# A change to a kernel

A Trainium2 kernel in raw Bass. Each change is traced through the code before it is run; then its result is given, and at the end why.

## The inputs

From the reference program:

~~~python
kernel_name = 'mk_gps_d1_gnn_r8_ec9a5a'
~~~

The reference program's inputs, by name, type and shape:

~~~text
x: float32 [6250, 256]
src: int32 [200000]
dst: int32 [200000]
edge_type_32: int32 [200000]
edge_weight1: float32 [200000, 1]
L0_gnn_bases: float32 [8, 256, 256]
L0_gnn_w_comp: float32 [32, 8]
L0_mix_Wq: float32 [256, 256]
L0_mix_Wk: float32 [256, 256]
L0_mix_Wv: float32 [256, 256]
L0_mix_Wm: float32 [256, 256]
L0_mix_W1: float32 [512, 512]
L0_mix_W2: float32 [512, 256]
L0_mix_g1: float32 [256]
L0_mix_b1: float32 [256]
L0_mix_g2: float32 [256]
L0_mix_b2: float32 [256]
L0_ffn_Wr: float32 [256, 8]
L0_ffn_br: float32 [8]
L0_ffn_W1: float32 [8, 256, 256]
L0_ffn_b1: float32 [8, 256]
L0_ffn_g1: float32 [8, 256]
L0_ffn_be1: float32 [8, 256]
L0_ffn_m1: float32 [8, 256]
L0_ffn_v1: float32 [8, 256]
L0_ffn_W2: float32 [8, 256, 256]
L0_ffn_b2: float32 [8, 256]
L0_ffn_g2: float32 [8, 256]
L0_ffn_be2: float32 [8, 256]
L0_ffn_m2: float32 [8, 256]
L0_ffn_v2: float32 [8, 256]
L0_ffn_Wo: float32 [8, 256, 256]
L0_ffn_bo: float32 [8, 256]
~~~

## The kernel

This version passes the check below. Parts that the changes do not touch are left out, as marked.

~~~python
import concourse.bass as bass
from concourse import mybir
from contextlib import ExitStack
F32 = mybir.dt.float32
F32R = mybir.dt.float32r
BF16 = mybir.dt.bfloat16
I32 = mybir.dt.int32
ALU = mybir.AluOpType
ACT = mybir.ActivationFunctionType
AX = mybir.AxisListType
P = 128
NODES, C = 6250, 256
EDGES = 200000
RELS, BASES = 32, 8
HEADS = 8
HD = C // HEADS
EXPERTS = 8
KH = C // P
TILES = -(-NODES // P)
LAST = NODES - (TILES - 1) * P
CHUNKS = -(-EDGES // P)
FULLC = EDGES // P
TAILE = EDGES - FULLC * P
CB = -(-CHUNKS // P)
CREST = CHUNKS - (CB - 1) * P
GN = P // BASES
GROUPS = -(-NODES // GN)
STEPS = CHUNKS + GROUPS - 1
SUP = 4
SUPERS = -(-TILES // SUP)
PADTILES = SUP * SUPERS
SGROUPS = SUP * P // GN
DUMP = SUPERS * SGROUPS
UN = 16
# ... lines 35 to 41 stand in the diff
PLAIN = 2
FIRST = M1_ITS + PLAIN + BLK
ITERS = FIRST + (SUPERS - 1) * BLK
SB = 16
SPAD = SB * P
EARLY = 8
# ... lines 48 to 59 left out
def gps_layer(nc, x, src, dst, etype, eweight, bases, w_comp, Wq, Wk, Wv, Wm, W1, W2, g1, b1, g2, b2,
              Wr, br, fW1, fb1, fg1, fbe1, fm1, fv1, fW2, fb2, fg2, fbe2, fm2, fv2, Wo, bo, out):
    ctx = ExitStack()
    with ctx:
        sems = {}
        def sem(name):
            if name not in sems:
                sems[name] = ctx.enter_context(nc.semaphore(name))
            return sems[name]
        place_of = {}
        def sb(name, shape, dt=F32):
            place_of[name] = -(-nc.sbuf_base // 32) * 32
            return ctx.enter_context(nc.sbuf_tensor(name, shape, dt))
        rec = nc.dram_tensor("edge_records", [CHUNKS, 4 * P], I32).ap()
        srt = nc.dram_tensor("sorted_edges", [CHUNKS * P, 4], I32).ap()
        gflat = nc.dram_tensor("step_groups", [SPAD, 1], I32).ap()
        relS = nc.dram_tensor("step_types", [SPAD, P], F32).ap()
        xnD = nc.dram_tensor("normed_nodes", [TILES * P, C], F32).ap()
# ... lines 78 to 84 stand in the diff
        ones = sb("ones", [P, P])
        iota16 = sb("iota16", [P, GN])
        relcol = sb("relcol", [P, 1])
# ... lines 88 to 94 stand in the diff
        headmask = sb("headmask", [P, 4])
# ... lines 96 to 98 left out
        br_s = sb("br_s", [P, EXPERTS])
# ... lines 100 to 105 stand in the diff
        wq_s = w_one[:, 0:EW].rearrange("p (k n) -> p k n", k=KH)
# ... lines 107 to 116 left out
        def carver(name, words):
            t = sb(name, [P, words])
            place = [0]
            def carve(n, at=None):
                a = place[0] if at is None else at
                place[0] = max(place[0], a + n)
                assert place[0] <= words, (name, place[0])
# ... lines 124 to 130 stand in the diff
        relb = carve(BATCH * P)
        relhot = carve(BATCH * P)
        t0 = (RING + ACCR) * C + 4 * BATCH * P
        table = carve(3 * SPAD).rearrange("p (f s) -> p f s", f=3)
        grow = carve(GROWS).bitcast(I32)
# ... lines 136 to 142 stand in the diff
        diag = carve(2 * P, RING * C + CB * P // 2).rearrange("p (u n) -> p u n", u=2)
# ... lines 144 to 154 stand in the diff
            over(n, [KH, SUP * P], "feed", (11 + i) * SUP * C)
            for i, n in enumerate(("x1t_high", "x1t_low", "h1_high", "h1_low")))
        one = [0]
        def m1_carve(words):
            at = one[0]
            one[0] += words
            return ffn(words, at)
        xt, xs, sst = (m1_carve(M1_PER * C).rearrange("p (j n) -> p j n", j=M1_PER) for _ in range(3))
        xnt, qst = (m1_carve(M1_PER * C).rearrange("p (j k n) -> p j k n", j=M1_PER, k=KH) for _ in range(2))
        hst = m1_carve(M1_PER * 2 * C).rearrange("p (j n) -> p j n", j=M1_PER)
        ek, rk, eq, rq, ksb = (m1_carve(C) for _ in range(5))
# ... lines 166 to 171 stand in the diff
            so[0] += words
            return ffn(words, at)
        s_dst = carve_s(CHUNKS).bitcast(I32)
# ... lines 175 to 189 left out
        so[0] = 11400
        bnrow = carve_s(10 * P)[0:2 * EXPERTS, :].rearrange("p (v n) -> p v n", v=10)
        bnt = carve_s(4 * P)[0:2 * EXPERTS, :].rearrange("p (v n) -> p v n", v=4)
# ... lines 193 to 204 stand in the diff
        gb1 = sb("gb1", [P, 2, KH])
# ... lines 206 to 225 left out
        tcol = sb("tcol", [P, CB])
        fgf = sb("fgf", [P, CB])
        cnt = sb("cnt", [P, SUPERS - 1])
# ... lines 229 to 240 stand in the diff
        def halves(ap):
            return ap.rearrange("p (k n) -> p k n", k=KH)
        PS = ctx.enter_context(nc.psum_tensor("PS", [P, 8 * 512], F32))
        def bank(n, a=0, b=512):
            return PS[:, n * 512 + a:n * 512 + b]
        B_ONE, B_MIX, B_L, B_O = 2, 3, 4, 6
        B_TURN, B_KV, B_Q, B_W, B_ACC = 3, 4, 5, 6, 7
        def slot(k):
            return (k % 4) * C
        def wait_apart(eng, name, value):
            eng.wait_ge(sem(name), value)
            eng.sem_inc(sem("passed"), 1)
        LEAD, DLEAD = 1, 16
# ... lines 254 to 261 left out
        def start_ahead(eng, who):
            for name in LED[who]:
# ... lines 264 to 270 stand in the diff
        class Chain:
            def __init__(self, eng, name):
                self.eng, self.name, self.base, self.n = eng, name, 0, 0
# ... lines 274 to 278 left out
            def need(self):
                self.eng.wait_ge(sem(self.name), self.base + self.n)
            def __call__(self, ins, apart=False):
                self.put(ins)
                if apart:
                    wait_apart(self.eng, self.name, self.base + self.n)
# ... lines 285 to 290 left out
        def _(sp):
# ... lines 292 to 311 left out
            sp.dma_start(rec[FULLC:CHUNKS, :].rearrange("a (f e) -> a f e", f=4)[:, :, TAILE:P],
                         padc[:, :].rearrange("a (f e) -> a f e", f=4)).then_inc(sem("rec_in"), 16)
            sp.wait_ge(sem("dve_const"), 6)
            zero = zrow[:, 0:C].unsqueeze(1)
# ... lines 316 to 323 stand in the diff
                    load_nodes(i, h)
            for n in range(2, len(LED_DMA)):
                dma_ahead(sp, LED_DMA[n], n)
            sp.wait_ge(sem("ln_st0"), DLEAD + 16 * LG)
# ... lines 328 to 353 left out
            with nc.allow_non_contiguous_dma(reason="one word per chunk"):
                sp.wait_ge(sem("dve_const"), 7)
                sp.dma_start(fdst[:, 0:CB - 1], rec[0:(CB - 1) * P, P:P + 1].rearrange(
                    "(j p) a -> p (j a)", p=P), allow_slow_non_contiguous=True).then_inc(sem("fdst_in"), 16)
                sp.dma_start(fdst[0:CREST, CB - 1:CB], rec[(CB - 1) * P:CHUNKS, P:P + 1]
                             ).then_inc(sem("fdst_in"), 16)
                sp.wait_ge(sem("gint_ready"), 1)
                sp.dma_start(gflat.rearrange("(j p) a -> p (j a)", p=P), gint[:, :],
                             allow_slow_non_contiguous=True).then_inc(sem("grow_in"), 16)
            sp.wait_ge(sem("grow_in"), 16)
            sp.dma_start(grow[:, 1:SPAD + 1], gflat.rearrange("s a -> a s").to_broadcast([P, SPAD])
                         ).then_inc(sem("grow_in"), 16)
            with sp.Fori(0, SB // 4) as i:
                for u in range(4):
                    sp.wait_ge(sem("fld_type"), 4 * i + u + 1)
                    sp.dma_start(relS[bass.ds((4 * i + u) * P, P), :], ifld[:, u, 2, :]
                                 ).then_inc(sem(f"rels_out{u}"), 16)
# ... lines 371 to 380 stand in the diff
            load_types(1)
            sp.wait_ge(sem("ln_st0"), DLEAD + 16 * (LG + 1))
            sp.wait_ge(sem("ln_st1"), DLEAD + 16 * LG)
            sp.sem_inc(sem("xn_ready"), 1)
            def load_m1(t, j, n=P):
                sp.dma_start(xt[:, j, :], xnD[bass.ds(t * P, P), :]).then_inc(sem(f"xt_in{j}"), 16)
                sp.dma_start(xs[0:n, j, :], x[bass.ds(t * P, n), :]).then_inc(sem(f"xt_in{j}"), 16)
# ... lines 388 to 402 stand in the diff
            def supers(s):
                sp.load(oregs, order[0:1, 0, bass.ds(s, 2)])
                return [sp.snap(r, min_val=0, max_val=SUPERS - 1) for r in oregs]
# ... lines 406 to 413 left out
            def load_shift(n, tile):
                wait_apart(sp, "m2_base", LEAD + n)
# ... lines 416 to 428 stand in the diff
                sp.dma_start(split_in[u][:, :, :, :, :].bitcast(F32).rearrange("p l a k n -> p l (a k n)"),
# ... lines 430 to 438 stand in the diff
                                     ).then_inc(sem("raw_in"), 16)
                    if k == 6:
                        next_types(it)
                    for j in range(ahead):
                        if k == 5 * j + 4:
                            wait_apart(sp, "m1_tp", M1_PER * it + j + 1)
                            wait_apart(sp, "m1_plus", LEAD + M1_PER * it + j + 1)
                            t = M1_PER * it + M1_PER + j
                            load_m1(t, j, P if ahead == M1_PER else LAST)
                    if k == UN - 2 and matrix:
                        wait_apart(sp, "m1_low", LEAD + it + 1)
# ... lines 450 to 458 stand in the diff
                        load_query(n + 1, nxt)
                    if half == 0 and k == 14:
                        load_shift(n, tile)
# ... lines 462 to 474 stand in the diff
                        load_expert(0 if fed is None else SUP * EXPERTS * fed + SUP * e, 0)
# ... lines 476 to 482 left out
                        load_hidden(n + 1, nxt)
# ... lines 484 to 490 stand in the diff
            sp.wait_ge(sem("grow_in"), 32)
            sp.wait_ge(sem("tables_ready"), 1)
            with sp.Fori(0, M1_ITS - 2) as i:
                m1_it(i, M1_PER, True)
# ... lines 495 to 509 stand in the diff
            M2_AT = M1_ITS + PLAIN
            for n in range(SUP):
                first, second = supers(0)
# ... lines 513 to 519 stand in the diff
            def block_supers(b):
                sp.load([creg], order[0:1, 0, bass.ds(b, 1)])
# ... lines 522 to 530 left out
            sup = sp.snap(creg, min_val=0, max_val=SUPERS - 1)
            for b in (SUPERS - 1, SUPERS):
                for e in range(EXPERTS):
                    if e < EXPERTS - 1:
                        load_expert(SUP * EXPERTS * (b - 1) + SUP * e, e + 1)
                    elif b < SUPERS:
# ... lines 537 to 556 stand in the diff
            for q in range(4):
                iota(relcol[32 * q:32 * q + 32, :], [[0, 1]], 1)
            pool.wait_ge(sem("dve_const"), 1)
            const(pool.affine_select(out=ident[:, :], in_=ident[:, :], compare_op=ALU.not_equal, fill=1.0, base=0,
                                     pattern=[[-1, P]], channel_multiplier=1))
            pool.wait_ge(sem("dve_const"), 8)
            const(pool.affine_select(out=rowmask[:, :], in_=rowmask[:, :], compare_op=ALU.is_gt, fill=0.0, base=NODES,
                                     pattern=[[-P, TILES]], channel_multiplier=-1))
            pool.wait_ge(sem("flag_ready"), 1)
            unsorted = pool.value_load(flag[0:1, 0:1], min_val=0, max_val=1)
            with pool.If(unsorted > 0):
                pool.iota(s_iota, [[1, SORTK]], base=0, channel_multiplier=0,
                          allow_small_or_imprecise_dtypes=True).then_inc(sem("s_const"), 1)
                pool.wait_ge(sem("s_lowone"), 1)
                pool.affine_select(out=s_low, in_=s_low, compare_op=ALU.is_gt, fill=0.0, base=0,
                                   pattern=[[1, P]], channel_multiplier=-1).then_inc(sem("s_const"), 1)
                with pool.Fori(0, CHUNKS) as i:
                    wait_apart(pool, "s_recs", i + 1)
                    pool.indirect_dma_start(out=srt, out_offset=bass.IndirectOffsetOnAxis(ap=s_idx, axis=0),
                                            in_=s_rec, in_offset=None).then_inc(sem("s_scat"), 16)
            pool.wait_ge(sem("rec_ready"), 1)
            with pool.Fori(0, SB // 4) as i:
                for u in range(4):
                    wait_apart(pool, "col_ready", 8 * i + 2 * u + 2)
                    pool.indirect_dma_start(out=irec[:, u, :], out_offset=None, in_=rec,
# ... lines 582 to 597 stand in the diff
            for q in range(4):
                act.wait_ge(sem("dve_const"), 3)
                act.dma_start(wblk[32 * q:32 * q + 32, BASES * q:BASES * (q + 1)], w_comp).then_inc(sem("w_in"), 16)
# ... lines 601 to 630 left out
                act.dma_start(rawD[n * EXPERTS:(n + 1) * EXPERTS, :, :], w).then_inc(sem("setup_out"), 16)
# ... lines 632 to 796 left out
        def _(dve):
            def tt(o, a, b, op):
                return dve.tensor_tensor(o, a, b, op)
# ... lines 800 to 867 left out
            with dve.If(unsorted > 0):
# ... lines 869 to 896 left out
                with dve.Fori(0, CHUNKS) as i:
# ... lines 898 to 901 left out
                    dve.wait_ge(sem("s_scat"), DLEAD + 16 * i)
# ... lines 903 to 908 left out
                for j in range(CB):
# ... lines 910 to 912 left out
                    to = s_blk[0:n, 1, :].rearrange("p (f e) -> p f e", f=4)
# ... lines 914 to 920 stand in the diff
            link(tt(tcol[:, :], fgrp[:, :], chunk_no[:, :], ALU.add))
            link(dve.memset(tcol[0:1, 0:1], float(4 * SPAD)))
            def each(t, n):
                return t.unsqueeze(2).to_broadcast([P, t.shape[-1], n])
# ... lines 925 to 931 stand in the diff
# ... lines 932 to 934 left out
# ... lines 935 to 941 stand in the diff
            link(tt(less, every(s_ord[:, :], SUPERS), each(s_ord[:, :], SUPERS), ALU.is_lt))
            link(dve.tensor_reduce(s_rk[:, :], less, AX.X, ALU.add))
# ... lines 944 to 970 left out
            dve.tensor_copy(gint[:, :], gbase[:, 0, 0:SB]).then_inc(sem("gint_ready"), 1)
# ... lines 972 to 985 left out
            with dve.Fori(0, SB // 4) as i:
                for u in range(4):
                    dve.wait_ge(sem(f"irec_in{u}"), 16 * (i + 1))
                    dve.wait_ge(sem(f"rels_out{u}"), DLEAD + 16 * i)
# ... lines 990 to 1000 left out
# ... lines 1001 to 1007 stand in the diff
                dve.wait_ge(sem("sel_ready"), LEAD + NB * it)
                dve.tensor_tensor(hot, table[:, 1, bass.ds(it * UN, UN)].unsqueeze(2).to_broadcast([P, UN, GN]),
                                  iota16[:, :].unsqueeze(1).to_broadcast([P, UN, GN]), ALU.is_equal
                                  ).then_inc(sem("hot_ready"), 1)
            def coefs(it):
                dve.wait_ge(sem("coef_mm"), LEAD + it + 1)
                dve.wait_ge(sem("sel_ready"), LEAD + NB * it)
                dve.tensor_tensor(coef.rearrange("p (q j) b -> p q j b", q=4),
                                  bank(B_ONE, 0, P).rearrange("p (j q b) -> p q j b", q=4, b=BASES),
                                  table[:, 2, bass.ds(it * UN, UN)].rearrange("p (q j) -> p q j", q=4).unsqueeze(3
                                  ).to_broadcast([P, 4, BATCH, BASES]), ALU.mult).then_inc(sem("coef_ready"), 1)
            def select(it, q, free):
# ... lines 1020 to 1022 left out
                s = slice(q * BATCH, (q + 1) * BATCH)
                dve.tensor_tensor(selm[:, q % 2, :, :, :],
# ... lines 1025 to 1033 stand in the diff
            dve.wait_ge(sem("table_cp"), LEAD + SB)
            for u in range(4):
                dve.wait_ge(sem(f"rels_out{u}"), DLEAD + 16 * (SB // 4))
# ... lines 1037 to 1044 stand in the diff
            dve.wait_ge(sem("tables_ready"), 1)
# ... lines 1046 to 1048 left out
            def pair(it, p):
                dve.wait_ge(sem("mm_done"), it * UN + 2 * p + 2 + RING)
                if p == 0:
# ... lines 1052 to 1066 stand in the diff
                    rel_hot(it + 1)
                if p == 3:
                    select(it, 3, s + 2 * BATCH + RING)
                if p == 5:
                    coefs(it + 1)
                    dst_hot(it + 1)
                if p == 6:
                    select(it + 1, 0, s + 3 * BATCH + RING)
                if p == 7:
                    select(it + 1, 1, s + 4 * BATCH + RING)
                    dve.wait_ge(sem("acc_done"), s + UN + ALEAD)
                    keeps(it + 1)
# ... lines 1079 to 1082 left out
            def m1_q(t, i, j):
                dve.wait_ge(sem("m1_qparts"), LEAD + 2 * t + 2)
                dve.wait_ge(sem(f"m1_out{j}"), DLEAD + 48 * i)
                dve.scalar_tensor_tensor(qst[:, j, :, :].rearrange("p k n -> p (k n)"), eq, 1.0, rq, ALU.min, ALU.add
                                         ).then_inc(sem("m1_q"), 1)
            def m1_plus(t, i, j):
                dve.wait_ge(sem("w_in"), 16 * 18)
                dve.wait_ge(sem(f"xt_in{j}"), 32 * (i + 1))
                dve.wait_ge(sem(f"m1_out{j}"), DLEAD + 48 * i)
                link(tt(sst[:, j, :], xt[:, j, :], lnw[:, 1, :], ALU.add))
                tt(sst[:, j, :], sst[:, j, :], xs[:, j, :], ALU.add).then_inc(sem("m1_plus"), 1)
            def split_low(i):
                dve.wait_ge(sem("m1_high"), i + 1)
# ... lines 1096 to 1102 stand in the diff
                    if p == 0:
                        m1_plus(t, i, 0)
                    if p == 1:
                        m1_k(t)
                    if p == 2:
                        m1_q(t, i, 0)
                    if p == 2 and tiles > 1:
                        m1_plus(t + 1, i, 1)
                    if p == 3 and tiles > 1:
                        m1_k(t + 1)
                    if p == 4 and tiles > 1:
                        m1_q(t + 1, i, 1)
                    if p == 4 and matrix:
                        split_low(i)
                    if p == 5 and tiles > 2:
                        m1_plus(t + 2, i, 2)
                    if p == 6 and tiles > 2:
# ... lines 1120 to 1135 stand in the diff
                            a = h * (P + 1)
# ... lines 1137 to 1143 left out
            def moments(n):
                mlink.put(dve.bn_stats(lst[:, n, :], bank(B_MIX, 0, C)))
                wait_apart(dve, "mix_chain", mlink.base + mlink.n)
# ... lines 1147 to 1220 left out
            for n in range(SUP):
                if n:
                    mix_turn(n)
                for half in range(2):
                    it = M1_ITS + PLAIN + 2 * n + half
# ... lines 1226 to 1232 stand in the diff
            def sum_up(b, j, fed):
# ... lines 1234 to 1243 left out
            def row_aggr(j):
                wait_apart(dve, "rows_chain", blink.base + blink.n)
# ... lines 1246 to 1262 left out
            def per(t):
# ... lines 1264 to 1302 left out
            def block_it(it, b, e, fed, prep, mixed):
# ... lines 1304 to 1309 left out
                for p in range(UN // 2):
# ... lines 1311 to 1352 left out
                        o_add(fed, e, (0, 1))
# ... lines 1354 to 1360 stand in the diff
                for e in range(BLK):
                    block_it(FIRST + BLK + i * BLK + e, i + 1, e, i, True, True)
# ... lines 1363 to 1366 left out
        def _(pe):
            def mm(o, a, b, start=True, stop=True):
# ... lines 1369 to 1375 stand in the diff
            unsorted = pe.value_load(flag[0:1, 0:1], min_val=0, max_val=1)
            with pe.If(unsorted > 0):
                pe.wait_ge(sem("s_const"), 4)
                with pe.Fori(0, CHUNKS) as i:
                    pe.wait_ge(sem("s_chain"), i * 6 + 3)
                    mm(bank(0, 0, SORTK), s_low, s_one)
                    mm(bank(1, 0, SORTK), s_all, s_one).then_inc(sem("s_mm"), 1)
            pe.wait_ge(sem("count_ready"), 2)
            mm(bank(2, 0, SUPERS - 1), ones[:, :], cnt[:, :]).then_inc(sem("count_sum"), 1)
# ... lines 1385 to 1389 left out
            for a in range(4):
                last = pe.transpose(bank(3, 2 * EXPERTS * a, 2 * EXPERTS * (a + 1)), bnt[:, a, :],
# ... lines 1392 to 1402 left out
            def coef_mm(it):
                pe.wait_ge(sem("relhot_ready"), it + 1)
                pe.wait_ge(sem("coef_ready"), LEAD + it)
                for j in range(BATCH):
                    last = mm(bank(B_ONE, 4 * BASES * j, 4 * BASES * (j + 1)), relhot[:, j * P:(j + 1) * P], wblk[:, :])
# ... lines 1408 to 1463 left out
            def m1_it(i, tiles, more):
                for k in range(UN):
                    step(i, k)
                    if k == 10:
                        coef_mm(i + 1)
                    j = k // 5
                    if j < tiles:
                        t = M1_PER * i + j
                        if k % 5 == 0:
                            m1_kv(t, j)
                        if k % 5 == 1:
                            m1_query(t, j)
                            if more:
                                m1_turn(t + 1, i + (j + 1) // M1_PER, (j + 1) % M1_PER)
                        if k % 5 == 2:
                            m1_w1(t, j, 0)
                            m1_w1(t, j, 1)
                        if k % 5 == 3:
                            m1_w1(t, j, 2)
                            m1_w1(t, j, 3)
                        if k % 5 == 4:
                            m1_acc(t)
# ... lines 1486 to 1523 left out
            def mix_w2(n):
                pe.wait_ge(sem("m2_h"), LEAD + n + 1)
                for h in range(4):
                    last = mm(bank(B_MIX, 0, C), ht[:, h, :], w2_s[:, h, :], h == 0, h == 3)
# ... lines 1528 to 1554 left out
                        mixing(n, half, k)
# ... lines 1556 to 1567 stand in the diff
            def row_turn(b, j):
# ... lines 1569 to 1571 left out
            def logits(b):
                pe.wait_ge(sem("b_xt"), LEAD + SUP * b + SUP)
                for j in range(SUP):
                    for h in range(KH):
                        last = mm(bank(B_ONE, P + C + j * EXPERTS, P + C + (j + 1) * EXPERTS),
                                  x1t[:, h, j * P:(j + 1) * P], wr_s[:, h, :], h == 0, h == KH - 1)
                last.then_inc(sem("r_lg"), 1)
            def layer(o, w, frm, low, low_name, low_count):
# ... lines 1580 to 1585 left out
                for h in range(KH):
                    last = part(w[:, 0, :, :], low, h, False, h == KH - 1)
# ... lines 1588 to 1686 left out
~~~

## The check

Each version is built for the chip and then run in the instruction-level simulator with its race detector on. The run must end, and the outputs must be finite and agree with the reference within bounds. A version can fail by a data race, a semaphore race, a deadlock, NaN or inf, wrong values, a read of memory that it has not written, or a refusal by the build. The simulator fills memory that was never written with NaN and refuses most reads of bytes that still belong to an earlier tile. The race detector takes semaphore waits and drains, with what follows from them, as order. Queue order serves between TensorE's matmuls and transposes, except in the row-tile case below; on another engine it does not order a compute instruction's write after an earlier compute instruction's read, whatever the distance. It also counts as data races, when nothing orders them, two engines on one PSUM bank and 32-partition quadrant, reads included; two matmuls from different row tiles of one tiling mode into one bank and quadrant; and two Pool instructions in which different Q7 cores both read or both write the same 16 partitions, the cores being counted from each operand's start partition. A wait on an engine's compute instruction covers its earlier compute instructions. Most reads of SBUF or PSUM bytes last written under another tensor's name are refused, padding included.

## Change 1, to the kernel above

~~~diff
--- before.py
+++ after.py
@@ -35,7 +35,7 @@
 BATCH = 4
 NB = UN // BATCH
 RING = UN
-ACCR = 8
+ACCR = UN
 BLK = 8
 M1_PER = 3
 M1_ITS = -(-TILES // M1_PER)
@@ -78,7 +78,8 @@
         queryD = nc.dram_tensor("mix_queries", [PADTILES * P, C], F32).ap()
         hiddenD = nc.dram_tensor("mix_hidden", [PADTILES * P, 2 * C], F32).ap()
         shiftD = nc.dram_tensor("mix_shifted", [PADTILES * P, C], F32).ap()
-        aggD = nc.dram_tensor("aggregates", [DUMP + 1, P, C], F32).ap()
+        stepD = nc.dram_tensor("step_sums", [ITERS * UN + 1, P, C], F32).ap()
+        lastD = nc.dram_tensor("last_steps", [4 * P, 1], I32).ap()
         rawD = nc.dram_tensor("expert_weights", [2 * EXPERTS, C, C], F32).ap()
         splitD = nc.dram_tensor("expert_split", [2 * EXPERTS, P, 2 * KH * C], F32).ap()
         ident = sb("ident", [P, P])
@@ -88,7 +89,9 @@
         chunk_no = sb("chunk_no", [P, CB])
         slot_no = sb("slot_no", [P, SB])
         step_no = sb("step_no", [P, SB])
-        first_group = sb("first_group", [P, SUPERS - 1])
+        super_at = sb("super_at", [P, SUPERS])
+        first_group = super_at[:, 1:SUPERS]
+        group_no = sb("group_no", [P, 4])
         super_no = sb("super_no", [P, SUPERS])
         wblk = sb("wblk", [P, 4 * BASES])
         kvmask = sb("kvmask", [P, P])
@@ -100,6 +103,7 @@
         bo_s = sb("bo_s", [EXPERTS, C])
         bases_s = sb("bases_s", [P, BASES, KH, C])
         bnc = sb("bnc", [P, 4, 2 * EXPERTS])
+        last_row = sb("last_row", [1, 4 * P], I32)
         order = sb("order", [1, 2, SUPERS + 1], I32)
         EW = KH * C
         w_one = sb("w_one", [P, 5 * EW])
@@ -124,7 +128,7 @@
                 return t[:, a:a + n]
             return carve
         GROWS = SPAD + 2
-        carve = carver("steps", RING * C + ACCR * C + 4 * BATCH * P + 3 * SPAD + GROWS + UN * GN + UN * BASES + 2 * UN)
+        carve = carver("steps", RING * C + ACCR * C + 4 * BATCH * P + 3 * SPAD + GROWS + UN * GN + UN * BASES + 3 * UN)
         ring = carve(RING * C).rearrange("p (r n) -> p r n", r=RING)
         acc = carve(ACCR * C).rearrange("p (r n) -> p r n", r=ACCR)
         selm = carve(2 * BATCH * P).rearrange("p (u s n b) -> p u s n b", u=2, s=BATCH, b=BASES)
@@ -136,7 +140,7 @@
         hot = carve(UN * GN).rearrange("p (s n) -> p s n", s=UN)
         coef = carve(UN * BASES).rearrange("p (s b) -> p s b", s=UN)
         keepc = carve(UN)
-        idxc = carve(UN).bitcast(I32)
+        idxc = carve(2 * UN).bitcast(I32).rearrange("p (u s) -> p u s", u=2)
         irec = carve(4 * 4 * P, 0).bitcast(I32).rearrange("p (u n) -> p u n", u=4)
         ifld = carve(4 * 3 * P, 4 * 4 * P).rearrange("p (u f n) -> p u f n", u=4, f=3)
         junk = carve(CB * P // 2, RING * C).bitcast(BF16)
@@ -144,11 +148,13 @@
         CHKP, CHKN = 125, EDGES // 125
         chk_a, chk_b = (carve(CHKN, t0 + n * CHKN).bitcast(I32)[0:CHKP, :] for n in range(2))
         chk_c = carve(CHKN, t0 + 2 * CHKN)[0:CHKP, :]
+        PADE = P - TAILE
+        padc = carve(4 * PADE, t0 + 3 * CHKN).bitcast(I32)[0:1, :]
         FEED = 15 * SUP * C
         ffn = carver("feed", FEED)
         def tiled():
             return ffn(SUP * C).rearrange("p (j n) -> p j n", j=SUP)
-        at_in = ffn(2 * 8 * C).rearrange("p (u h g n) -> p u h g n", u=2, h=KH, g=8)
+        at_in = ffn(2 * 8 * C).rearrange("p (u g n) -> p u g n", u=2, g=8)
         mo4, x1, x1n, oacc = (tiled() for _ in range(4))
         x1t, h1, h2 = (ffn(KH * SUP * P).rearrange("p (k n) -> p k n", k=KH) for _ in range(3))
         x1t_high, x1t_low, h1_high, h1_low = (
@@ -166,6 +172,8 @@
         raw_s = m1_carve(EW)
         split_s = over("split_s", [2, EW], "feed", one[0])
         m1_carve(2 * EW)
+        vx = m1_carve(KH * (P + 1)).rearrange("p (k n) -> p k n", k=KH)
+        last_junk = m1_carve(SPAD // 2).bitcast(BF16)
         so = [0]
         def carve_s(words):
             at = so[0]
@@ -193,12 +201,12 @@
         bnd = carve_s(2 * P)[0:2 * EXPERTS, :].rearrange("p (l n) -> p l n", l=2)
         nrw = carve_s(4 * 2 * P).rearrange("p (v n) -> p v n", v=4)
         nri = carve_s(2 * P).bitcast(I32)
+        cmp_a, cmp_b = (carve_s(SB * SUPERS).rearrange("p (s n) -> p s n", s=SB) for _ in range(2))
         mix = carver("mixbuf", 13 * C)
         shifted, msb, n1, mo2 = (mix(C) for _ in range(4))
         qt, mst, nt = (mix(C).rearrange("p (k n) -> p k n", k=KH) for _ in range(3))
         hpart, hsum, ht = (mix(2 * C).rearrange("p (k n) -> p k n", k=4) for _ in range(3))
         lnx = mix(2 * LT * C, 0).rearrange("p (h t n) -> p h t n", h=2, t=LT)
-        vx = sb("vx", [P, KH, P + 1])
         kvb = sb("kvb", [P, KH, P + 4])
         zt = sb("zt", [P, HEADS])
         zi = sb("zi", [P, HEADS])
@@ -229,12 +237,10 @@
         s_at = sb("s_at", [P, SUPERS + 1])
         s_len, s_ord, s_rk, s_new, s_off, s_end, s_seq = (
             sb(n, [P, SUPERS]) for n in ("s_len", "s_ord", "s_rk", "s_new", "s_off", "s_end", "s_seq"))
-        cmp_a = sb("cmp_a", [P, SB, SUPERS])
-        cmp_b = sb("cmp_b", [P, SB, SUPERS])
         sdel = sb("sdel", [P, SB])
         spad = sb("spad", [P, SB])
-        PADE = P - TAILE
-        padc = sb("padc", [1, 4 * PADE], I32)
+        last_n, last_at, last_off, last_pad = (sb(n, [P, 4]) for n in ("last_n", "last_at", "last_off", "last_pad"))
+        last_i = sb("last_i", [P, 4], I32)
         zrow = sb("zrow", [P, KH * (P + 1)])
         flag = sb("flag", [1, 1], I32)
         flagf = sb("flagf", [P, 1])
@@ -264,7 +270,7 @@
                 eng.sem_inc(sem(name), LEAD)
         LED_DMA = ["ln_st0", "ln_st1", "out_st", "split_out"] + \
                   [f"m1_out{j}" for j in range(M1_PER)] + \
-                  [f"rels_out{u}" for u in range(4)] + [f"flush{r}" for r in range(ACCR // 2)]
+                  [f"rels_out{u}" for u in range(4)] + [f"step_out{q}" for q in range(NB)]
         lead_s = sb("lead_s", [1, 4 * (len(LED_DMA) + 1)])
         def dma_ahead(eng, name, n):
             eng.dma_start(lead_s[:, 4 * n:4 * n + 4], x[0:1, 0:4]).then_inc(sem(name), DLEAD)
@@ -316,8 +322,7 @@
             for t, a, b in ((queryD, 0, C), (shiftD, 0, C), (hiddenD, 0, C), (hiddenD, C, 2 * C)):
                 sp.dma_start(rows(t[TILES * P:PADTILES * P, a:b], PADTILES - TILES),
                              zero.to_broadcast([P, PADTILES - TILES, C])).then_inc(sem("setup_out"), 16)
-            sp.dma_start(aggD[GROUPS:DUMP + 1, :, :].rearrange("g p n -> p g n"),
-                         zero.to_broadcast([P, DUMP + 1 - GROUPS, C])).then_inc(sem("setup_out"), 16)
+            sp.dma_start(stepD[ITERS * UN, :, :], zrow[:, 0:C]).then_inc(sem("setup_out"), 16)
             with sp.Fori(1, LG) as i:
                 for h in range(2):
                     sp.wait_ge(sem(f"ln_st{h}"), DLEAD + 16 * i)
@@ -371,10 +376,9 @@
             for u in range(4):
                 sp.wait_ge(sem(f"rels_out{u}"), DLEAD + 16 * (SB // 4))
             def load_types(it):
-                for q in range(4):
-                    s = relS[bass.ds(it * UN + q * BATCH, BATCH), :].rearrange("(a s) e -> a (s e)", a=1)
-                    sp.dma_start(relb[32 * q:32 * q + 32, :], s.to_broadcast([32, BATCH * P])
-                                 ).then_inc(sem("types_in"), 16)
+                s = relS[bass.ds(it * UN, UN), :].rearrange("(q s) e -> q (s e)", q=4).unsqueeze(1)
+                sp.dma_start(relb, s.to_broadcast([4, RELS, BATCH * P])
+                             ).then_inc(sem("types_in"), 16)
             load_types(0)
             sp.wait_ge(sem("sel_ready"), LEAD)
             sp.wait_ge(sem("relhot_ready"), 1)
@@ -388,15 +392,13 @@
             for j in range(M1_PER):
                 load_m1(j, j)
             sp.wait_ge(sem("setup_out"), 16 * 7)
-            gregs = [sp.alloc_register(f"group{k}") for k in range(UN + 1)]
             oregs = [sp.alloc_register(f"super{k}") for k in range(2)]
-            def groups(it):
-                sp.load(gregs, grow[0:1, bass.ds(it * UN + 1, UN + 1)])
-                return [sp.snap(r, min_val=0, max_val=DUMP) for r in gregs]
-            def flush(it, g, k):
+            lregs = [sp.alloc_register(f"last{k}") for k in range(8)]
+            def keep_steps(it, k):
+                q = k // BATCH
                 wait_apart(sp, "acc_done", it * UN + k + 1 + ALEAD)
-                sp.dma_start(aggD[bass.ds(g[k], 1), :, :].rearrange("a p n -> p (a n)"), acc[:, k % ACCR, :],
-                             cond=(g[k + 1] != g[k])).then_inc(sem(f"flush{k % ACCR // 2}"), 16)
+                sp.dma_start(stepD[bass.ds(it * UN + q * BATCH, BATCH), :, :].rearrange("s p n -> p s n"),
+                             acc[:, q * BATCH:(q + 1) * BATCH, :]).then_inc(sem(f"step_out{q}"), 16)
             def next_types(it):
                 sp.wait_ge(sem("relhot_ready"), it + 2)
                 load_types(it + 2)
@@ -416,13 +418,15 @@
                 sp.dma_start(shifted[:, :], shiftD[bass.ds(tile * P, P), :]).then_inc(sem("shift_in"), 16)
             def load_agg(b, j, sup):
                 u = j % 2
+                sp.load(lregs, last_row[0:1, bass.ds((sup * SUP + j) * 8, 8)])
                 wait_apart(sp, "b_mm", LEAD + SUP * b + j - 1)
-                for h in range(KH):
-                    sp.dma_start(at_in[:, u, h, :, :], aggD[bass.ds((sup * SUP + j) * 8, 8), :, h * P:(h + 1) * P
-                                                           ].rearrange("g p n -> p g n")).then_inc(sem(f"at_in{u}"), 16)
-            def flushed(it):
-                for r in range(ACCR // 2):
-                    sp.wait_ge(sem(f"flush{r}"), DLEAD + 32 * (2 * it + 1))
+                for g in range(8):
+                    t = sp.snap(lregs[g], min_val=0, max_val=ITERS * UN)
+                    sp.dma_start(at_in[:, u, g, :], stepD[bass.ds(t, 1), :, :].rearrange("a p n -> p (a n)")
+                                 ).then_inc(sem(f"at_in{u}"), 16)
+            def kept(it):
+                for q in range(NB):
+                    sp.wait_ge(sem(f"step_out{q}"), DLEAD + 16 * (it + (q < EARLY // BATCH)))
             def load_expert(done, e):
                 u = e % 2
                 wait_apart(sp, "f_l3", LEAD + done)
@@ -430,9 +434,9 @@
                              splitD.rearrange("(l e) p n -> e p l n", l=2)[e, :, :, :]).then_inc(sem(f"fw_in{u}"), 16)
                 sp.dma_start(fo_in[u], rows(Wo[e, :, :], KH)).then_inc(sem(f"fw_in{u}"), 16)
             def m1_it(it, ahead, matrix):
-                g = groups(it)
                 for k in range(UN):
-                    flush(it, g, k)
+                    if k % BATCH == BATCH - 1:
+                        keep_steps(it, k)
                     if k == 1 and matrix:
                         wait_apart(sp, "m1_low", LEAD + it)
                         sp.dma_start(halves(raw_s), rows(rawD[bass.ds(it, 1), :, :].rearrange("a k n -> (a k) n"), KH)
@@ -450,9 +454,9 @@
                         sp.dma_start(splitD[bass.ds(it, 1), :, :].rearrange("a p n -> (a p) n"),
                                      split_s[:, :, :].bitcast(F32).rearrange("p a n -> p (a n)")).then_inc(sem("split_out"), 16)
             def mix_it(it, n, half, tile, nxt):
-                g = groups(it)
                 for k in range(UN):
-                    flush(it, g, k)
+                    if k % BATCH == BATCH - 1:
+                        keep_steps(it, k)
                     if k == 6:
                         next_types(it)
                     if half == 0 and k == 8:
@@ -462,13 +466,13 @@
                     if half == 1 and k == 13:
                         load_hidden(n + 1, nxt)
             def block_it(it, b, e, s, fed):
-                g = groups(it)
                 j = e // 2
                 tile = s[0] * SUP + j
                 nxt = s[0] * SUP + j + 1 if j < SUP - 1 else s[1] * SUP
                 n = SUP * b + SUP + j
                 for k in range(UN):
-                    flush(it, g, k)
+                    if k % BATCH == BATCH - 1:
+                        keep_steps(it, k)
                     if k == 2 and fed is not None and e < EXPERTS - 1:
                         load_expert(SUP * EXPERTS * fed + SUP * e, e + 1)
                     if k == 2 and e == EXPERTS - 1:
@@ -484,7 +488,7 @@
                     if e < 2 and k == 11:
                         load_agg(b, e + 2, s[2])
                     if e == BLK - 1 and k == 10:
-                        flushed(it)
+                        kept(it)
                         load_agg(b + 1, 0, s[0])
                     if e == BLK - 1 and k == 13:
                         load_agg(b + 1, 1, s[0])
@@ -495,15 +499,21 @@
             m1_it(M1_ITS - 2, 1, True)
             m1_it(M1_ITS - 1, 0, False)
             for it in range(M1_ITS, M1_ITS + PLAIN):
-                g = groups(it)
                 for k in range(UN):
-                    flush(it, g, k)
+                    if k % BATCH == BATCH - 1:
+                        keep_steps(it, k)
                     if k == 6:
                         next_types(it)
                     if it == M1_ITS + PLAIN - 1 and k == 8:
                         for j in range(M1_PER):
                             sp.wait_ge(sem(f"m1_out{j}"), DLEAD + 48 * (M1_ITS - 1 + (j == 0)))
                         sp.wait_ge(sem("split_out"), DLEAD + 16 * 2 * EXPERTS)
+                        sp.wait_ge(sem("gint_ready"), 2)
+                        with nc.allow_non_contiguous_dma(reason="one word per group"):
+                            sp.dma_start(lastD.rearrange("(j p) a -> p (j a)", p=P), last_i[:, :],
+                                         allow_slow_non_contiguous=True).then_inc(sem("grow_in"), 16)
+                        sp.wait_ge(sem("grow_in"), 48)
+                        sp.dma_start(last_row[:, :], lastD.rearrange("s a -> a s")).then_inc(sem("grow_in"), 16)
                         first, second = supers(0)
                         load_query(0, first * SUP)
                         load_hidden(0, first * SUP)
@@ -513,7 +523,8 @@
                 for half in range(2):
                     it = M2_AT + 2 * n + half
                     mix_it(it, n, half, first * SUP + n, first * SUP + n + 1 if n < SUP - 1 else second * SUP)
-            flushed(FIRST - 1)
+            kept(FIRST - 1)
+            sp.wait_ge(sem("grow_in"), 64)
             load_agg(0, 0, first)
             load_agg(0, 1, first)
             creg = sp.alloc_register("super_now")
@@ -537,20 +548,21 @@
                         load_expert(SUP * EXPERTS * (b - 1) + SUP * e, 0)
                     if b < SUPERS and e < 2:
                         load_agg(b, e + 2, sup)
-            sp.wait_ge(sem("types_in"), 64 * (ITERS + 2))
+            sp.wait_ge(sem("types_in"), 16 * (ITERS + 2))
             sp.wait_ge(sem("query_in"), 16 * (PADTILES + 1))
             sp.wait_ge(sem("hidden_in"), 16 * (PADTILES + 1))
-            for r in range(ACCR // 2):
-                sp.wait_ge(sem(f"flush{r}"), DLEAD + 64 * ITERS)
+            for q in range(NB):
+                sp.wait_ge(sem(f"step_out{q}"), DLEAD + 16 * ITERS)
             sp.wait_ge(sem("out_st"), DLEAD + 16 * 2 * SUPERS)
         @block.gpsimd
         def _(pool):
             dma_ahead(pool, "s_scat", len(LED_DMA))
             const = Chain(pool, "pool_const")
-            def iota(o, pattern, cm=0, base=0):
-                const(pool.iota(o, pattern, base=base, channel_multiplier=cm, allow_small_or_imprecise_dtypes=True))
+            def iota(o, pattern, cm=0):
+                const(pool.iota(o, pattern, base=0, channel_multiplier=cm, allow_small_or_imprecise_dtypes=True))
             iota(iota16[:, :], [[1, GN]])
-            iota(first_group[:, :], [[SGROUPS, SUPERS - 1]], 0, SGROUPS)
+            iota(super_at[:, :], [[SGROUPS, SUPERS]])
+            iota(group_no[:, :], [[P, 4]], 1)
             iota(super_no[:, :], [[1, SUPERS]])
             iota(chunk_no[:, :], [[P, CB]], 1)
             iota(slot_no[:, :], [[P, SB]], 1)
@@ -582,16 +594,17 @@
                                             in_offset=bass.IndirectOffsetOnAxis(ap=colc[:, u:u + 1], axis=0)
                                             ).then_inc(sem(f"irec_in{u}"), 16)
             pool.wait_ge(sem("xn_ready"), 1)
-            def steps(it):
+            def steps(it, u):
+                pool.wait_ge(sem("idx_ready"), it + 1)
                 for k in range(UN):
-                    if k % BATCH == 0:
-                        pool.wait_ge(sem("idx_ready"), NB * it + k // BATCH + 1)
                     wait_apart(pool, "mm_done", it * UN + k + 1)
                     pool.indirect_dma_start(out=ring[:, k, :], out_offset=None, in_=xnD,
-                                            in_offset=bass.IndirectOffsetOnAxis(ap=idxc[:, k:k + 1], axis=0)
+                                            in_offset=bass.IndirectOffsetOnAxis(ap=idxc[:, u, k:k + 1], axis=0)
                                             ).then_inc(sem(f"row_in{k // 2}"), 16)
-            with pool.Fori(0, ITERS) as it:
-                steps(it)
+            with pool.Fori(0, ITERS // 2) as i:
+                for u in range(2):
+                    steps(2 * i + u, u)
+            steps(ITERS - 1, (ITERS - 1) % 2)
         @block.scalar
         def _(act):
             start_ahead(act, "act")
@@ -914,7 +927,7 @@
                     dve.tensor_copy(to[:, 0:3, :], frm[:, 0:3, :]).then_inc(sem("s_turn"), 1)
                     dve.tensor_copy(to[:, 3, :].bitcast(F32), frm[:, 3, :].bitcast(F32)).then_inc(sem("s_turn"), 1)
             dve.wait_ge(sem("fdst_in"), 32)
-            dve.wait_ge(sem("pool_const"), 11)
+            dve.wait_ge(sem("pool_const"), 12)
             link(dve.tensor_scalar(fgrp[:, :], fdst[:, :], 4, None, ALU.logical_shift_right))
             link(dve.tensor_copy(fgf[:, :], fgrp[:, :]))
             link(dve.memset(fgf[0:1, 0:1], float(FAR_GROUP)))
@@ -925,7 +938,7 @@
             def every(t, n):
                 return t.unsqueeze(1).to_broadcast([P, n, t.shape[-1]])
             before = cmp_a[:, 0:SUPERS - 1, 0:CB]
-            link(tt(before, every(fgf[:, :], SUPERS - 1), each(first_group[:, :], CB), ALU.is_lt))
+            link(tt(before, every(fgf[:, :], SUPERS - 1), each(first_group, CB), ALU.is_lt))
             dve.tensor_reduce(cnt[:, :], before, AX.X, ALU.add).then_inc(sem("count_ready"), 1)
             for j in range(CB):
                 if j >= 2:
@@ -935,7 +948,7 @@
             dve.wait_ge(sem("count_sum"), 2)
             link(dve.memset(s_at[:, 0:1], 0.0))
             link(dve.memset(s_at[:, SUPERS:SUPERS + 1], float(STEPS)))
-            link(tt(s_at[:, 1:SUPERS], bank(2, 0, SUPERS - 1), first_group[:, :], ALU.add))
+            link(tt(s_at[:, 1:SUPERS], bank(2, 0, SUPERS - 1), first_group, ALU.add))
             link(tt(s_len[:, :], s_at[:, 1:SUPERS + 1], s_at[:, 0:SUPERS], ALU.subtract))
             link(dve.scalar_tensor_tensor(s_ord[:, :], s_len[:, :], 16.0, super_no[:, :], ALU.mult, ALU.add))
             less, more = cmp_a[:, 0:SUPERS, :], cmp_b[:, 0:SUPERS, :]
@@ -1001,7 +1014,7 @@
                 dve.wait_ge(sem("fld_type"), 4 * i + 4)
                 column(4 * i + 7, 3)
             def rel_hot(it):
-                dve.wait_ge(sem("types_in"), 64 * (it + 1))
+                dve.wait_ge(sem("types_in"), 16 * (it + 1))
                 dve.wait_ge(sem("coef_mm"), LEAD + it)
                 dve.tensor_scalar(relhot, relb, relcol[:, 0:1], None, ALU.is_equal).then_inc(sem("relhot_ready"), 1)
             def dst_hot(it):
@@ -1025,9 +1038,8 @@
                                   hot[:, s, :].unsqueeze(3).to_broadcast([P, BATCH, GN, BASES]),
                                   coef[:, s, :].unsqueeze(2).to_broadcast([P, BATCH, GN, BASES]), ALU.mult
                                   ).then_inc(sem("sel_ready"), 1)
-            def indices(it, q):
-                dve.tensor_copy(idxc[:, q * BATCH:(q + 1) * BATCH], table[:, 0, bass.ds(it * UN + q * BATCH, BATCH)]
-                                ).then_inc(sem("idx_ready"), 1)
+            def indices(it, u):
+                dve.tensor_copy(idxc[:, u, :], table[:, 0, bass.ds(it * UN, UN)]).then_inc(sem("idx_ready"), 1)
             def keeps(it):
                 dve.tensor_tensor(keepc, grow[:, bass.ds(it * UN + 1, UN)], grow[:, bass.ds(it * UN, UN)], ALU.is_equal
                                   ).then_inc(sem("keepc_ready"), 1)
@@ -1037,8 +1049,7 @@
             rel_hot(0)
             dst_hot(0)
             coefs(0)
-            for q in range(NB):
-                indices(0, q)
+            indices(0, 0)
             for q in range(2):
                 select(0, q, RING)
             dve.wait_ge(sem("grow_in"), 32)
@@ -1052,15 +1063,15 @@
                     dve.wait_ge(sem("keepc_ready"), it + 1)
                 for k in (2 * p, 2 * p + 1):
                     dve.wait_ge(sem("acc_done"), it * UN + k + ALEAD)
-                    if k % 2 == 0:
-                        dve.wait_ge(sem(f"flush{k % ACCR // 2}"), DLEAD + 64 * it + 32 * (k // ACCR))
+                    if k % BATCH == 0:
+                        dve.wait_ge(sem(f"step_out{k // BATCH}"), DLEAD + 16 * it)
                     dve.scalar_tensor_tensor(acc[:, k % ACCR, :], acc[:, (k - 1) % ACCR, :], keepc[:, k:k + 1],
                                              PS[:, slot(k):slot(k) + C], ALU.mult, ALU.add
                                              ).then_inc(sem("acc_done"), 1)
-            def ahead(it, p):
+            def ahead(it, p, u):
                 s = it * UN
-                if p % 2 == 1:
-                    indices(it + 1, p // 2)
+                if p == 0:
+                    indices(it + 1, 1 - u)
                 if p == 1:
                     select(it, 2, s + BATCH + RING)
                 if p == 2:
@@ -1096,7 +1107,7 @@
                 dve.wait_ge(sem("split_out"), DLEAD + 16 * i)
                 tt(split_s[:, 1, :], raw_s, split_s[:, 0, :].bitcast(F32), ALU.subtract).then_inc(sem("m1_low"), 1)
             m0 = link.n
-            def m1_it(i, tiles, matrix):
+            def m1_it(i, u, tiles, matrix):
                 t = M1_PER * i
                 for p in range(UN // 2):
                     pair(i, p)
@@ -1120,16 +1131,35 @@
                         m1_k(t + 2)
                     if p == 7 and tiles > 2:
                         m1_q(t + 2, i, 2)
-                    ahead(i, p)
-            with dve.Fori(0, M1_ITS - 1) as i:
-                link.n = m0 + i * M1_PER
-                m1_it(i, M1_PER, True)
+                    ahead(i, p, u)
+            with dve.Fori(0, (M1_ITS - 1) // 2) as i:
+                link.n = m0 + i * (2 * M1_PER)
+                for u in range(2):
+                    m1_it(2 * i + u, u, M1_PER, True)
             link.n = m0 + (M1_ITS - 1) * M1_PER
-            m1_it(M1_ITS - 1, 1, False)
+            m1_it(M1_ITS - 1, 0, 1, False)
+            def last_steps():
+                for j in range(4):
+                    link(dve.tensor_scalar(last_junk, grow[:, 1:SPAD + 1], group_no[:, j:j + 1], 0.0, ALU.is_le, ALU.add,
+                                           accum_out=last_n[:, j:j + 1]))
+                inside, below = cmp_a[:, 0:4, :], cmp_b[:, 0:4, :]
+                link(dve.tensor_scalar(last_at[:, :], group_no[:, :], float(SGROUPS), None, ALU.subtract))
+                link(tt(inside, each(group_no[:, :], SUPERS), every(super_at[:, :], 4), ALU.is_ge))
+                link(tt(below, each(last_at[:, :], SUPERS), every(super_at[:, :], 4), ALU.is_lt))
+                link(tt(inside, inside, below, ALU.mult))
+                link(tt(below, inside, every(s_off[:, :], 4), ALU.mult))
+                link(dve.tensor_reduce(last_off[:, :], below, AX.X, ALU.add))
+                link(dve.scalar_tensor_tensor(last_at[:, :], last_n[:, :], -1.0, last_off[:, :], ALU.add, ALU.subtract))
+                link(dve.tensor_scalar(last_pad[:, :], group_no[:, :], float(GROUPS), float(2 * SPAD), ALU.is_ge, ALU.mult))
+                link(tt(last_at[:, :], last_at[:, :], last_pad[:, :], ALU.max))
+                dve.tensor_scalar(last_i[:, :], last_at[:, :], float(ITERS * UN), None, ALU.min
+                                  ).then_inc(sem("gint_ready"), 1)
             for it in range(M1_ITS, M1_ITS + PLAIN):
                 for p in range(UN // 2):
                     pair(it, p)
-                    ahead(it, p)
+                    ahead(it, p, it % 2)
+                    if it == M1_ITS and p == 2:
+                        last_steps()
                     if it == M1_ITS and p == 0:
                         dve.wait_ge(sem("m1_acc"), LEAD + TILES)
                         for h in range(KH):
@@ -1226,7 +1256,7 @@
                     for p in range(UN // 2):
                         pair(it, p)
                         mixing(n, half, p, n > 0, n, False)
-                        ahead(it, p)
+                        ahead(it, p, it % 2)
             blink = Chain(dve, "rows_chain")
             rlink = Chain(dve, "router_chain")
             BROWS, BROUTE = 2 * SUP + 5, 3
@@ -1354,7 +1384,7 @@
                     if fed is not None and p == 7:
                         o_add(fed, e, (2, 3))
                     if it is not None:
-                        ahead(it, p)
+                        ahead(it, p, (FIRST + e) % 2)
             for e in range(BLK):
                 block_it(FIRST + e, 0, e, None, True, True)
             with dve.Fori(0, SUPERS - 2) as i:
@@ -1369,7 +1399,7 @@
                 return pe.matmul(o, a, b, start=start, stop=stop)
             start_ahead(pe, "pe")
             pe.wait_ge(sem("dve_const"), 19)
-            pe.wait_ge(sem("pool_const"), 11)
+            pe.wait_ge(sem("pool_const"), 12)
             pe.wait_ge(sem("count_ready"), 1)
             mm(bank(2, 0, 1)[0:1, :], flagf[0:CHKP, :], ones[0:CHKP, 0:1]).then_inc(sem("count_sum"), 1)
             pe.wait_ge(sem("flag_ready"), 1)
@@ -1556,12 +1586,12 @@
             pe.wait_ge(sem("bases_in"), 16 * KH)
             def combine(b, j, part):
                 if part == 0:
-                    pe.wait_ge(sem(f"at_in{j % 2}"), 32 * (2 * b + j // 2 + 1))
+                    pe.wait_ge(sem(f"at_in{j % 2}"), 128 * (2 * b + j // 2 + 1))
                     pe.wait_ge(sem("b_r"), LEAD + SUP * b + j)
-                agg = at_in[:, j % 2, :, :, :].rearrange("p h g (n b) -> p h (g n) b", b=BASES)
+                agg = at_in[:, j % 2, :, :].rearrange("p g (h n b) -> p h g n b", h=KH, b=BASES)
                 for a in range(2 * part, 2 * part + 2):
                     for h in range(KH):
-                        last = mm(bank(B_ONE, P, P + C), agg[:, h, :, a], bases_s[:, a, h, :],
+                        last = mm(bank(B_ONE, P, P + C), agg[:, h, :, :, a], bases_s[:, a, h, :],
                                   a == 0 and h == 0, a == BASES - 1 and h == KH - 1)
                 if part == 3:
                     last.then_inc(sem("b_mm"), 1)
~~~

### Trace

1. The diff in order.
- ACCR goes 8 to 16. `aggD` becomes `stepD` [1969,128,256], and `lastD` [512,1] is new.
- `first_group` becomes a view of `super_at`; `group_no`, `last_row`, `last_*` are new.
- "steps" grows for acc and two-slot `idxc`. `padc`, `vx`, `cmp_a` and `cmp_b` move into carvers; `last_junk` is new.
- `at_in` becomes [p,u,g,n]; semaphores flush0..3 become step_out0..3.
- `load_types` becomes one DMA. `flush`/`groups` become `keep_steps`; `flushed` becomes `kept`; `load_agg` reads by register.
- Pool: two-slot steps. DVE: `indices(it,u)`, M1 unrolled by two, `last_steps`. pool_const 11 becomes 12. `combine` gets a new view and count.

2. Constants: TILES 49, CHUNKS 1563, GROUPS 391, STEPS 1953, SUPERS 13, DUMP 416, M1_ITS 17, FIRST 27, ITERS 123, SPAD 2048. ITERS*UN is 1968, so the last `keep_steps` writes rows 1964..1967 and row 1968 stays the zero row.

3. Carver "steps": 4096+4096+2048+6144+2050+256+128+48 = 18866 words, which is the declared sum. t0 = 10240. `padc` sits at 15040..15296, beyond the chk buffers and inside `table`. Could a table write reach padc before its DMA has read it? Table columns come from gathers of `rec`, which follow `rec_ready`, while padc's DMA signals `rec_in`. The setter of rec_ready is left out; the records could not be complete without that tail, so nothing printed points to a fault.

4. Carver "feed", 15360 words: xt, xs, sst take 2304, xnt and qst 1536, hst 1536, ek..ksb 1280, so raw_s starts at 6656 and split_s at 7168. vx is 8192..8450 and last_junk 8450..9474. From 11400: bnrow to 12680, bnt to 13192, bnd to 13448, nrw to 14472, nri to 14728, cmp_a and cmp_b to 15144. All fit.

5. Does vx or cmp_a meet a live neighbour? x1t starts at 8192, but serves block work after iteration 27; vx serves M1. `last_steps` uses cmp_a/cmp_b at iteration 17; h1_low (14336..15360) is block scratch. vx lies under the s_ scratch of the `unsorted` branch. If a constant column of vx is written before that branch, an unsorted input would destroy it. Both the writer of vx and that scratch are left out, so this stays unconfirmed.

6. SBUF growth: 8192 for acc, 64 for idxc, 2048 for last_row and about 100 small, less 1032 (vx), 1664 (cmp) and 1024 (padc): roughly 6.7 KB. The full total cannot be formed.

7. acc ring. DVE at k%4==0 waits `step_out{k//4} >= DLEAD+16*it`. At it=0, q=0 that is the lead only; at it=1 it is the DMA of acc[0:4] from iteration 0; at it=122 it is 122 DMAs. SP issues each after `acc_done` reaches `it*UN+k+1+ALEAD` with k=3,7,11,15. So DMA it of one q is issued only after DMA it-1 has fully landed, and two never share a semaphore in flight. The Trainium skill's DMA page warns about exactly that sharing; here it is absent. The final wait 16*123 matches.

8. The first step reads acc[:,15] instead of acc[:,7]. A zero keep factor would not remove NaN. The initial memset is left out; whether it is written through ACCR cannot be seen.

9. `kept(it)` at k==10: q=0 (k=3) and q=1 (k=7) have been issued it+1 times, q=2,3 it times. The waits are 16*(it+1) and 16*it, the same EARLY=8 coverage as the old 32*(2*it+1). After iteration 26, q=2,3 are awaited only 26 times; the old wait also covered only the first half of that iteration.

10. Index slots. `indices(it+1,1-u)` at p==0 follows pair(it,0), which waits mm_done `it*UN+2+RING`. PE has then consumed rows of it-1, so those gathers are complete and slot 1-u is free. idx_ready is 1 initially and it+2 after iteration it; Pool waits it+1. Pool runs 61*2 iterations and then steps(122,0). DVE parities: M1 2i+u, last M1 is 16 with u=0, then 17,18, 19..26 by it%2, blocks by (27+e)%2 with BLK even. All agree. Index loads for it+1 need no matmul of it+1, so there is no cycle.

11. M1 on DVE: 8 trips of two cover 0..15. link.n = m0+6i, and three links per call advance it to m0+6i+3 for u=1. The count before iteration 16 is m0+48, as written.

12. pool_const: iota16, super_at, group_no, super_no, chunk_no, slot_no are 6, relcol 4 gives 10, ident 11, rowmask 12. The old sum was 11. Both printed waits are raised to 12; hidden ones cannot be checked.

13. `load_types`: source [4,32,512] with a zero step in the middle, destination relb [128,512]. Element order gives partition 32q+r the row of q, the old result. The destination keeps partitions in dim 0, so the skill's rule on later partition steps is kept, and repetition is only in the source. Is the unequal rank accepted? Counts match at 65536, but no printed line settles the builder's behaviour; other printed DMAs have equal shapes. This is a real refusal risk. Count: 16 per load, waits 16*(it+1), final 16*125; one load is issued after the preceding relhot_ready. The last row is 2000, below 2048.

14. `last_steps`: last_n counts steps with group <= g; minus 1 it is the original position of the group's last step. `inside` picks the super with super_at <= g < super_at+32, and s_off moves the position into processing order if s_off is old minus new; its definition is left out. For g >= 391, last_pad is 4096, clipped by min to 1968, the zero row. All operations before the last, which raises gint_ready, are chained by link. The three-index operands are [P,4,13]; cmp slices 0:4 match.

15. Hand-off: DVE makes gint_ready 2 at iteration 17, SP waits it at iteration 18, k=8. grow_in goes 32, 48, 64, each awaited before the dependent DMA or load. lastD index j*128+p matches group_no = 128j+p. Loads read (sup*4+j)*8, at most 408..415. The waits added here are on DVE work of earlier steps and on SP's own DMAs, so this closes without deadlock.

16. `load_agg`: eight DMAs add 128 to at_in{u}; combine waits 128*(2b+j//2+1): b=0 gives 128 for j=0,1 and 256 for j=2,3; b=12 ends at 3328. Slot reuse waits b_mm LEAD+4b+j-1, meaning combine j-2 is finished. The registers are reloaded only after earlier DMAs issued. Each address is a value from `snap`, bounded by 1968.

17. `combine`: columns split as h*128+n*8+b. agg[:,h,:,:,a] is [128,8,16], steps 256 and 8, 128 stationary columns in (g n) order, the same node order as before. Partitions come from dim 0. fp32 with a stepped stationary is only slower; its extra dimension is a smaller builder risk.

18. Weighing: the counts, parities and layouts close. What remains open is the unequal-rank DMA into relb, the unseen SBUF total, the unseen acc[15] memset and the vx overlay on the unsorted branch. The riskiest new access is reuse of acc by whole quarters, closed by `dve.wait_ge(sem(f"step_out{k // BATCH}"), DLEAD + 16 * it)`. The forecast is a pass, with a build refusal as the leading alternative.

Verdict before the run: it passes the check (chance of passing: 69 in 100).

### Result

The version was refused by the build.

~~~text
AssertionError: matmul: the stationary operand (lhsT) lowers to [[15360, 128], [256, 8], [8, 16]], which must be a [K, M] pattern with exactly one free dimension (got 3 dims including the partition dim); slice or rearrange lhsT so its free dims merge (the compiler back end: "RHS AP can only have one free dimension")
  line 1690, in _: block_it(FIRST + e, 0, e, None, True, True)
  line 1670, in block_it: combine(b, e, k - 2)
  line 1594, in combine: last = mm(bank(B_ONE, P, P + C), agg[:, h, :, :, a], bases_s[:, a, h, :],
  line 1399, in mm: return pe.matmul(o, a, b, start=start, stop=stop)
~~~

## Trying a fix

Step 17 named the extra dimension. In the message, [256, 8] is the group step, [8, 16] the node step, and 256 is not 16*8. `at_in` must hold each half's eight groups 128 words apart, so (g n) merges; `load_agg` can split halves at its destination, keeping eight DMAs and count 128.

~~~diff
--- before.py
+++ after.py
@@ -155,5 +155,5 @@
         def tiled():
             return ffn(SUP * C).rearrange("p (j n) -> p j n", j=SUP)
-        at_in = ffn(2 * 8 * C).rearrange("p (u g n) -> p u g n", u=2, g=8)
+        at_in = ffn(2 * 8 * C).rearrange("p (u h g n) -> p u h g n", u=2, h=KH, g=8)
         mo4, x1, x1n, oacc = (tiled() for _ in range(4))
         x1t, h1, h2 = (ffn(KH * SUP * P).rearrange("p (k n) -> p k n", k=KH) for _ in range(3))
@@ -423,5 +423,5 @@
                 for g in range(8):
                     t = sp.snap(lregs[g], min_val=0, max_val=ITERS * UN)
-                    sp.dma_start(at_in[:, u, g, :], stepD[bass.ds(t, 1), :, :].rearrange("a p n -> p (a n)")
+                    sp.dma_start(at_in[:, u, :, g, :], halves(stepD[bass.ds(t, 1), :, :].rearrange("a p n -> p (a n)"))
                                  ).then_inc(sem(f"at_in{u}"), 16)
             def kept(it):
@@ -1589,8 +1589,8 @@
                     pe.wait_ge(sem(f"at_in{j % 2}"), 128 * (2 * b + j // 2 + 1))
                     pe.wait_ge(sem("b_r"), LEAD + SUP * b + j)
-                agg = at_in[:, j % 2, :, :].rearrange("p g (h n b) -> p h g n b", h=KH, b=BASES)
+                agg = at_in[:, j % 2, :, :, :].rearrange("p h g (n b) -> p h (g n) b", b=BASES)
                 for a in range(2 * part, 2 * part + 2):
                     for h in range(KH):
-                        last = mm(bank(B_ONE, P, P + C), agg[:, h, :, :, a], bases_s[:, a, h, :],
+                        last = mm(bank(B_ONE, P, P + C), agg[:, h, :, a], bases_s[:, a, h, :],
                                   a == 0 and h == 0, a == BASES - 1 and h == KH - 1)
                 if part == 3:
~~~

Each half now has groups 128 words apart and nodes 8 apart, so the stationary operand becomes one free dimension of 128 elements with step 8, as in the passing kernel. Source and destination of each DMA are both [128, 2, 128]; space and the 128 increments stay. The refusal hid everything that runs later: the DMA into `relb`, `last_steps` with unseen `s_off`, and the `vx` overlay. These are the main remaining risks, and a pass is still likelier. Chance of passing: 77 in 100.

The patched version passed the check.

The run confirms that the build accepts the operand and that the outputs agree with the reference; the version was not run on a chip. The patch cures the fault for the check and adds no order. It gives up the `[p, u, g, n]` layout of `at_in` and the 256-word run per partition, but keeps `stepD` and one DMA per group. The four edits were tested only together.

## Why change 1 failed

The rule stands in the build's message, which quotes the compiler back end for it: a stationary operand must have exactly one free dimension. Two free dims like the `[256, 8]` and `[8, 16]` here count as one only where the outer step equals the inner step times the inner count. Before the change the buffer kept each half of the columns apart, so a group held P words in a half. `"p h g (n b) -> p h (g n) b"` could then merge groups and nodes before `agg[:, h, :, a]` picked a basis.

On a chip. The build refuses this version, so no program exists and nothing reaches a chip.

The trace in hindsight. Step 17 went wrong. It wrote down the very pattern, "[128,8,16], steps 256 and 8", then assumed that a stepped stationary operand is "only slower" and left the extra dimension as "a smaller builder risk". It never asked whether the two dims can merge. The removed line had `(g n)` merged and the new line keeps `g n` apart, and that contrast was printed. Step 18 then said that the layouts close and left this operand out of its list of open risks.

Step 13 called the unequal-rank DMA into `relb` a real refusal risk; the patched version keeps that load and passes, so it is no fault under this check. Its last row is also miscounted: load 124 reads rows 1984 to 1999, not 2000. The patched version likewise keeps the first read of `acc[:, 15]`, the `vx` overlay and the SBUF growth that step 18 held open. The values of the inputs are not printed, so it is not shown whether the run took the `unsorted` branch; for that branch the pass alone does not settle the `vx` overlay.

To carry over. When a change reorders the layout of a buffer that feeds a matmul as lhsT, work out the step and count of each free dim and check that they merge into one: the outer step must equal the inner step times its count.
